# A change to a kernel

A Trainium2 kernel in raw Bass. Each change is traced through the code before it is run; then its result is given, and at the end why.

## The inputs

From the reference program:

~~~python
kernel_name = 'mk_xattn_ffn_d1_seqx_r8_46d9ff'
~~~

The reference program's inputs, by name, type and shape:

~~~text
x: float32 [64, 64, 128]
ctx_2048: float32 [64, 64, 256]
mask_BxS2_fk1: float32 [64, 64]
L0_xattn_W_src: float32 [256, 256]
L0_xattn_b_src: float32 [256]
L0_xattn_W_tgt: float32 [128, 128]
L0_xattn_b_tgt: float32 [128]
L0_xattn_W_out: float32 [128, 256]
L0_xattn_b_out: float32 [128]
L0_ffn_w_gate: float32 [352, 128]
L0_ffn_w_up: float32 [352, 128]
L0_ffn_w_down: float32 [128, 352]
~~~

## The kernel

This version passes the check below. Parts that the changes do not touch are left out, as marked.

~~~python
from contextlib import ExitStack
import concourse.bass as bass
from concourse import mybir
F32 = mybir.dt.float32
BF16 = mybir.dt.bfloat16
ALU = mybir.AluOpType
ACT = mybir.ActivationFunctionType
AX = mybir.AxisListType
P = 128
B, S, D = 64, 64, 128
C = 256
I = 352
H, HD = 8, 16
BLK = 16
TILES = 4
GT = TILES * P
NG = B * S // GT
NT = NG * TILES
PAIRS = H // 2
SUB = PAIRS - 1
IP = 384
NB_X, NB_H = D // BLK, I // BLK
WP = 88
WR = I // WP
WBLK = 2 * WR * NB_X
WALL = WBLK + IP // BLK
UNITS = NT // 2
LAST_U = UNITS - 1
D_BY_ACT = (NG - 3, NG - 2)
LAG = 7
EPS = 1e-5
BIG = 1e30
FLOOR = 1.0 + 2.0 ** -20
MAGIC = 2.0 ** 22
SIXTH_UP = (1.0 + 2.0 ** -22) / 6.0
SIX_DOWN = 6.0 * (1.0 - 2.0 ** -22)
PAD = 6e-12
TINY, TINY_UP = 1e-12, 1e-12 * (1.0 + 2.0 ** -22)
def on(g):
    return 0 <= g < NG
def evacuations():
    place = {}
    for m in range(NT + LAG + 1):
        if m % TILES == 1 and on(m // TILES + 1):
            place["x", m // TILES + 1] = len(place)
        if 0 <= m - LAG < NT:
            place["h", m - LAG] = len(place)
    return place
def xattn_ffn(nc, x, ctxT, mask_pairs, mask_rows, WsT, bkvq, WtT, WoT, bo, wg, wu, wd, out):
    with ExitStack() as ctx:
        def sb(name, shape, dt=F32):
            return ctx.enter_context(nc.sbuf_tensor(name, shape, dt))
        def sem(name):
            return ctx.enter_context(nc.semaphore(name))
# ... lines 55 to 72 left out
        mask_b = sb("mask_b", [P, NT, S])
        neg_mask = sb("neg_mask", [P, NT, S], BF16)
# ... lines 75 to 111 left out
        a_pair = ctx.enter_context(nc.psum_tensor("a_pair", [P, 2, 512], F32))
        bank = {i: ctx.enter_context(nc.psum_tensor(f"bank{i}", [P, 512], F32)) for i in (0, 1, 4, 5, 6, 7)}
# ... lines 114 to 121 left out
        ld_ws, ld_wt, ld_b, ld_o, ld_fw, ld_mb0, ld_mb = (
            sem(n) for n in ("ld_ws", "ld_wt", "ld_b", "ld_o", "ld_fw", "ld_mb0", "ld_mb"))
        out_d = [sem(f"out_d{s}") for s in range(2)]
        c_zero, c_id, c_sel, c_head, c_bk, mb_zero, v_zero, hq_zero, w_zero, nm_ok, bo_pe, bo_ok = (
            sem(n) for n in ("c_zero", "c_id", "c_sel", "c_head", "c_bk", "mb_zero", "v_zero", "hq_zero",
                             "w_zero", "nm_ok", "bo_pe", "bo_ok"))
# ... lines 128 to 131 left out
        pe_xnT, pe_k, pe_q, pe_v, pe_s, pe_mm, pe_T, pe_av, pe_rd, pe_o = (
            sem(n) for n in ("pe_xnT", "pe_k", "pe_q", "pe_v", "pe_s", "pe_mm", "pe_T", "pe_av", "pe_rd", "pe_o"))
# ... lines 134 to 136 left out
        stat2, aggr2, var2, nm2_ok, rstd2, xn2_ok, am2_ok, sc2_ok, up2_ok, iv2_ok, y2_ok, a2_ok, u2_ok, r2_ok, xq_ok = (
            sem(n) for n in ("stat2", "aggr2", "var2", "nm2_ok", "rstd2", "xn2_ok", "am2_ok", "sc2_ok", "up2_ok",
                             "iv2_ok", "y2_ok", "a2_ok", "u2_ok", "r2_ok", "xq_ok"))
        pe_x0, x0_ok, pe_t, t_ok, pe_g, pe_u, pe_dn = (
            sem(n) for n in ("pe_x0", "x0_ok", "pe_t", "t_ok", "pe_g", "pe_u", "pe_dn"))
        sg_ok, h_ok, amh_ok, ivr_ok, ivh_ok, sch_ok, yh_ok, ah_ok, uh_ok, rh_ok, hq_ok, d_ok = (
            sem(n) for n in ("sg_ok", "h_ok", "amh_ok", "ivr_ok", "ivh_ok", "sch_ok", "yh_ok", "ah_ok",
                             "uh_ok", "rh_ok", "hq_ok", "d_ok"))
        yt_ok, at_ok, ut_ok, rt_ok = (sem(n) for n in ("yt_ok", "at_ok", "ut_ok", "rt_ok"))
        hqt_ok = [sem(f"hqt_ok{t}") for t in range(2)]
        yo_ok = [sem(f"yo_ok{g}") for g in range(NG)]
        x_tiles = x.rearrange("(n p) d -> p n d", p=P)
        out_tiles = out.rearrange("(n p) d -> p n d", p=P)
        cT_halves = ctxT.rearrange("(c p) t -> p c t", p=P)
        t_place = evacuations()
        pad_ok = sem("pad_ok")
        sub_ok = sem("sub_ok")
        calm_ok = sem("calm_ok")
        pe_xh, xh_ok, pe_qh, qh_ok = sem("pe_xh"), sem("xh_ok"), sem("pe_qh"), sem("qh_ok")
        halves, half_bank = (slice(0, GT // 2), slice(GT // 2, GT)), (w0, o_bank)
        up_tile_ok, round_tile_ok = sem("up_tile_ok"), sem("round_tile_ok")
        w_thirds = (slice(0, WBLK // 2), slice(WBLK // 2, WBLK), slice(WBLK, WALL))
        def tiles(g):
            return slice(g * TILES, (g + 1) * TILES)
        def past(eng, semaphore, value):
            if value > 0:
                eng.wait_ge(semaphore, value)
        def load_pairs(eng, p, t, loaded):
            eng.dma_start(mask_b[32 * p:32 * p + 2, t, :].rearrange("b n s -> b (n s)"),
                          mask_pairs[:, t.start * S:t.stop * S]).then_inc(loaded, 16)
        block = ctx.enter_context(nc.Block())
        @block.sync
        def _(sp):
            def load_x(g):
                sp.dma_start(x_all[:, tiles(g), :], x_tiles[:, tiles(g), :]).then_inc(ld_x[g], 16)
            def load_c(g):
                past(sp, pe_v, g - 3)
                sp.dma_start(cT[g % 4][:, :, :], cT_halves[:, :, g * GT:(g + 1) * GT]).then_inc(ld_c[g], 16)
            def load_m(g):
                t = slice(g * GT, (g + 1) * GT)
                sp.dma_start(mask_bc[:, t], mask_rows[:, t].to_broadcast([P, GT])).then_inc(ld_m[g], 16)
            def store(g):
                sp.wait_ge(yo_ok[g], 1)
                sp.dma_start(out_tiles[:, tiles(g), :], y_out[g % 2][:, :, :]).then_inc(out_d[g % 2], 16)
            def store_last(part, t):
                sp.wait_ge(yo_ok[NG - 1], part)
                n = slice(NT - TILES + t.start, NT - TILES + t.stop)
                sp.dma_start(out_tiles[:, n, :], x_all[:, n, :]).then_inc(out_d[1], 16)
            load_x(0)
            load_c(0)
            sp.wait_ge(mb_zero, 1)
            for p in range(PAIRS // 2):
                load_pairs(sp, p, slice(0, TILES), ld_mb0)
            load_m(0)
            load_x(1)
            load_c(1)
            sp.wait_ge(w_zero, 2)
            sp.wait_ge(pe_xnT, 1)
            for r, w in ((0, wg), (1, wu)):
                sp.dma_start(w_all[0:WP, r * WBLK // 2:(r + 1) * WBLK // 2, :].rearrange("p (r n) k -> p r (n k)", r=WR),
                             w.rearrange("(r p) k -> p r k", p=WP)).then_inc(ld_fw, 16)
            sp.dma_start(w_all[:, WBLK:WBLK + NB_H, :].rearrange("p n k -> p (n k)"), wd).then_inc(ld_fw, 16)
            load_m(1)
            load_x(2)
            sp.dma_start(woT[:, :, :], WoT.rearrange("(c p) o -> p c o", p=P)).then_inc(ld_o, 16)
            sp.dma_start(b_out[:, 0, :], bo.to_broadcast([P, D])).then_inc(ld_o, 16)
            load_c(2)
            load_x(3)
            load_m(2)
            for g in range(3, NG):
                if g == 4:
                    sp.wait_ge(pe_av, 1)
                if g + 1 < NG:
                    load_x(g + 1)
                load_m(g)
                if g > 4:
                    sp.wait_ge(pe_av, g - 4)
                load_c(g)
            for g in range(NG - 1):
                store(g)
            store_last(1, slice(0, TILES - 1))
            store_last(2, slice(TILES - 1, TILES))
            sp.wait_ge(out_d[0], 16 * (NG // 2))
            sp.wait_ge(out_d[1], 16 * (NG // 2 + 1))
        @block.gpsimd
        def _(pool):
            def rstd1_only(g):
                pool.wait_ge(aggr1, g + 1)
                nc.gpsimd.tensor_scalar(ve1[:, tiles(g)], mv1[:, tiles(g), 1], EPS, 1.0, ALU.add, ALU.mult).then_inc(var1, 1)
                pool.wait_ge(var1, g + 1)
                nc.gpsimd.tensor_tensor(rs1[:, tiles(g)], ve1[:, tiles(g)], minus_half[:, :], ALU.pow).then_inc(rstd1, 1)
            def rstd1_of(g):
                pool.wait_ge(aggr1, g + 1)
                nc.gpsimd.tensor_scalar(ve1[:, tiles(g)], mv1[:, tiles(g), 1], EPS, 1.0, ALU.add, ALU.mult).then_inc(var1, 1)
                nc.gpsimd.tensor_scalar(nm1[:, tiles(g)], mv1[:, tiles(g), 0], -1.0, 0.0, ALU.mult, ALU.add).then_inc(nm1_ok, 1)
                pool.wait_ge(var1, g + 1)
                nc.gpsimd.tensor_tensor(rs1[:, tiles(g)], ve1[:, tiles(g)], minus_half[:, :], ALU.pow).then_inc(rstd1, 1)
                pool.wait_ge(rstd1, g + 1)
                pool.wait_ge(nm1_ok, g - 1)
                nc.gpsimd.tensor_tensor(nb1[:, tiles(g)], nm1[:, tiles(g)], rs1[:, tiles(g)], ALU.mult).then_inc(nb1_ok, 1)
            def rstd2_of(g):
                pool.wait_ge(aggr2, g + 1)
                nc.gpsimd.tensor_scalar(ve2[:, tiles(g)], mv2[:, tiles(g), 1], EPS, 1.0, ALU.add, ALU.mult).then_inc(var2, 1)
                nc.gpsimd.tensor_scalar(nm2[:, tiles(g)], mv2[:, tiles(g), 0], -1.0, 0.0, ALU.mult, ALU.add).then_inc(nm2_ok, 1)
                pool.wait_ge(var2, g + 1)
                nc.gpsimd.tensor_tensor(rs2[:, tiles(g)], ve2[:, tiles(g)], minus_half[:, :], ALU.pow).then_inc(rstd2, 1)
            def xn2_of(g):
                pool.wait_ge(rstd2, g + 1)
                pool.wait_ge(nm2_ok, g + 1)
                pool.wait_ge(x2_ok, g + 1)
                past(pool, am2_ok, g)
                past(pool, y2_ok, g)
                for j in range(TILES):
                    n = g * TILES + j
                    last = nc.gpsimd.tensor_scalar(xn2[:, j * NB_X:(j + 1) * NB_X, :].rearrange("p n k -> p (n k)"),
                                                   x_all[:, n, :], nm2[:, n:n + 1], rs2[:, n:n + 1], ALU.add, ALU.mult)
                last.then_inc(xn2_ok, 1)
            def scales2_of(g):
                pool.wait_ge(am2_ok, g + 1)
                past(pool, iv2_ok, g)
                nc.gpsimd.tensor_scalar(up2[:, :], am2[:, :], SIXTH_UP, TINY_UP, ALU.mult, ALU.max).then_inc(up2_ok, 1)
                past(pool, xq_ok, g)
                nc.gpsimd.tensor_scalar(sc2[:, :], am2[:, :], -1.0 / 6.0, -TINY, ALU.mult, ALU.min).then_inc(sc2_ok, 1)
            def weights_product(c):
                b = w_thirds[c]
                pool.wait_ge(wr_ok, c + 1)
                nc.gpsimd.tensor_tensor(w_all[:, b, :], wq_u[:, b, :],
                                        wq_nsc[:, b].unsqueeze(2).to_broadcast([P, b.stop - b.start, BLK]),
                                        ALU.mult).then_inc(wq_ok, 1)
            def add_bias(g):
                pool.wait_ge(bo_ok, 1)
                pool.wait_ge(xn_ok, g + 1)
                xs = x_all[:, tiles(g), :]
                nc.gpsimd.tensor_tensor(xs, xs, b_out[:, :, :].to_broadcast([P, TILES, D]), ALU.add).then_inc(xb_ok, 1)
            def expand_reciprocals(g):
                pool.wait_ge(rd_ok, g + 1)
                past(pool, pe_rd, g)
                nc.gpsimd.tensor_copy(rden_bc[:, :, :].rearrange("r j (h d) -> r (j h) d", d=HD),
                                      rden[:, :, :, :].rearrange("r j p e -> r (j p e)").unsqueeze(2).to_broadcast(
                                          [P, TILES * H, HD])).then_inc(rb_ok, 1)
            def y_of(g):
                pool.wait_ge(iv2_ok, g + 1)
                past(pool, r2_ok, g)
                nc.gpsimd.tensor_tensor(y2[:, :, :], xn2[:, :, :],
                                        iv2[:, :].unsqueeze(2).to_broadcast([P, TILES * NB_X, BLK]),
                                        ALU.mult).then_inc(y2_ok, 1)
            def xq_of(g):
                pool.wait_ge(r2_ok, g + 1)
                pool.wait_ge(sc2_ok, g + 1)
                nc.gpsimd.tensor_tensor(xq_all[:, tiles(g), :].rearrange("p t (n k) -> p (t n) k", k=BLK),
                                        r2[:, :, :],
                                        sc2[:, :].unsqueeze(2).to_broadcast([P, TILES * NB_X, BLK]),
                                        ALU.mult).then_inc(xq_ok, 1)
            nc.gpsimd.memset(ident[:, :], 0.0).then_inc(c_zero, 1)
            nc.gpsimd.memset(neg_ident[:, :], 0.0).then_inc(c_zero, 1)
            nc.gpsimd.memset(sel[:, :, :], 0.0).then_inc(c_zero, 1)
            nc.gpsimd.memset(minus_half[:, :], -0.5).then_inc(c_zero, 1)
            pool.wait_ge(c_zero, 4)
            nc.gpsimd.affine_select(out=ident[:, :], in_=ident[:, :], compare_op=ALU.not_equal, fill=1.0,
                                    base=0, pattern=[[-1, P]], channel_multiplier=1).then_inc(c_id, 1)
            nc.gpsimd.affine_select(out=neg_ident[:, :], in_=neg_ident[:, :], compare_op=ALU.not_equal, fill=-1.0,
                                    base=0, pattern=[[-1, P]], channel_multiplier=1).then_inc(c_id, 1)
            nc.gpsimd.affine_select(out=sel[0:2, :, :], in_=sel[0:2, :, :], compare_op=ALU.not_equal, fill=1.0,
                                    base=0, pattern=[[-1, 2], [0, S]], channel_multiplier=1).then_inc(c_id, 1)
            for s in range(2):
                nc.gpsimd.memset(val[s][:, :, :, :, :], 0.0).then_inc(v_zero, 1)
            rstd1_only(0)
            pool.wait_ge(ld_mb0, 16 * PAIRS)
            pool.wait_ge(mb_zero, 1)
            nc.gpsimd.tensor_scalar(neg_mask[:, tiles(0), :], mask_b[:, tiles(0), :], BIG, -BIG,
                                    ALU.mult, ALU.add).then_inc(nm_ok, 1)
            rstd1_only(1)
            pool.wait_ge(ld_mb, 16 * PAIRS)
            pool.wait_ge(mb_zero, 2)
            nc.gpsimd.tensor_scalar(neg_mask[:, TILES:, :], mask_b[:, TILES:, :], BIG, -BIG,
                                    ALU.mult, ALU.add).then_inc(nm_ok, 1)
            for i in range(2):
                nc.gpsimd.memset(hq[i][:, :, I:IP], 0.0).then_inc(hq_zero, 1)
                nc.gpsimd.memset(hh[i][:, :, BLK:BLK + 1], PAD).then_inc(pad_ok, 1)
            def attn_step(k):
                g1, g2, g4, g5 = k, k - 1, k - 3, k - 4
                if on(g4):
                    rstd2_of(g4)
                    xn2_of(g4)
                if on(g5):
                    xq_of(g5)
                if on(g4):
                    scales2_of(g4)
                if k == 1:
                    rstd1_of(2)
                    pool.wait_ge(wiv_ok, 1)
                    nc.gpsimd.tensor_tensor(wq_y[:, :, :], w_all[:, :, :],
                                            wq_iv[:, :].unsqueeze(2).to_broadcast([P, WALL, BLK]),
                                            ALU.mult).then_inc(wy_ok, 1)
# ... lines 331 to 348 left out
            def y_unit(u):
                i = u % 2
                pool.wait_ge(ivh_ok, u + 1)
                pool.wait_ge(h_ok, 2 * u + 2)
                past(pool, rh_ok, u - 1)
                nc.gpsimd.tensor_tensor(yh[i][:, :, :], hh[i][:, :, 0:BLK],
                                        ivh[i][:, :].unsqueeze(2).to_broadcast([P, 2 * NB_H, BLK]),
                                        ALU.mult).then_inc(yh_ok, 1)
            def h_scales(u):
                pool.wait_ge(amh_ok, u + 1)
                past(pool, hq_ok, u - 3)
                nc.gpsimd.tensor_scalar(sch[u % 4][:, :], amh[u % 2][:, :], -1.0 / 6.0, -TINY,
                                        ALU.mult, ALU.min).then_inc(sch_ok, 1)
            def hq_unit(u):
                i = u % 2
                pool.wait_ge(rh_ok, u + 1)
                pool.wait_ge(sch_ok, u + 1)
                past(pool, pe_t, t_place["h", 2 * u - 3] + 1 if u >= 2 else 0)
                nc.gpsimd.tensor_tensor(hq[i][:, :, 0:I].rearrange("p t (n k) -> p t n k", k=BLK),
                                        rh[i][:, :, :].rearrange("p (t n) k -> p t n k", t=2),
                                        sch[u % 4][:, :].rearrange("p (t n) -> p t n", t=2).unsqueeze(3).to_broadcast(
                                            [P, 2, NB_H, BLK]),
                                        ALU.mult).then_inc(hq_ok, 1)
            def y_tile(t):
                pool.wait_ge(ivh_ok, UNITS)
                pool.wait_ge(h_ok, NT)
                pool.wait_ge(rh_ok, LAST_U - 1)
                b = slice(t * NB_H, (t + 1) * NB_H)
                nc.gpsimd.tensor_tensor(yh[1][:, b, :], hh[1][:, b, 0:BLK],
                                        ivh[1][:, b].unsqueeze(2).to_broadcast([P, NB_H, BLK]), ALU.mult).then_inc(yt_ok, 1)
            def hq_tile(t):
                u = LAST_U - 1
                b = slice(t * NB_H, (t + 1) * NB_H)
                if t == 0:
                    pool.wait_ge(round_tile_ok, 1)
                else:
                    pool.wait_ge(rh_ok, u + 1)
                pool.wait_ge(sch_ok, u + 1)
                pool.wait_ge(pe_t, t_place["h", 2 * u - 3] + 1)
                nc.gpsimd.tensor_tensor(hq[u % 2][:, t, 0:I].rearrange("p (n k) -> p n k", k=BLK), rh[u % 2][:, b, :],
                                        sch[u % 4][:, b].unsqueeze(2).to_broadcast([P, NB_H, BLK]),
                                        ALU.mult).then_inc(hq_ok, 1)
            def hq_first_tile():
                pool.wait_ge(rt_ok, 1)
                pool.wait_ge(sch_ok, UNITS)
                pool.wait_ge(pe_t, t_place["h", NT - 5] + 1)
                nc.gpsimd.tensor_tensor(hq[1][:, 0, 0:I].rearrange("p (n k) -> p n k", k=BLK), rh[1][:, 0:NB_H, :],
                                        sch[LAST_U % 4][:, 0:NB_H].unsqueeze(2).to_broadcast([P, NB_H, BLK]),
                                        ALU.mult).then_inc(hqt_ok[0], 1)
# ... lines 398 to 431 left out
        def _(act):
            def normalise1(g):
                act.wait_ge(nb1_ok, g - 1)
                act.wait_ge(ld_x[g], 16)
                past(act, pe_xnT, g - 1)
                for j in range(TILES):
                    n = g * TILES + j
                    last = nc.scalar.activation(xn[g % 2][:, j, :], x_all[:, n, :], ACT.Identity,
                                                bias=nb1[:, n:n + 1], scale=rs1[:, n:n + 1])
                last.then_inc(xn_ok, 1)
            def v_evac(g):
                s = g % 2
                act.wait_ge(pe_v, g + 1)
                past(act, pe_av, g - 1)
                act.wait_ge(v_zero, 2)
                vp = (w0 if g > 0 else av_bank)[:, :].rearrange("r (t p e d) -> r t p e d", t=TILES, p=PAIRS, e=2)
                for b in range(2):
                    for e in range(2):
                        last = nc.scalar.copy(val[s][64 * e:64 * e + 64, :, b, :, HD * e:HD * (e + 1)],
                                              vp[64 * b:64 * b + 64, :, :, e, :])
                last.then_inc(v_ok, 1)
            def av_evac(g):
                act.wait_ge(pe_av, g + 1)
                past(act, updT_ok, g)
                nc.scalar.copy(updU[:, :], (av_bank if g < NG - 1 else last_av)[:, :]).then_inc(av_ok, 1)
            def xnT_evac(g):
                act.wait_ge(pe_xnT, g + 1)
                past(act, pe_o, g - 2)
                nc.scalar.copy(xnT[g % 3][:, :], w0[:, :]).then_inc(xnT_ok, 1)
            def k_evac(g, e):
                act.wait_ge(pe_k, g + 1)
                past(act, pe_s, g - 1)
                act.wait_ge(c_bk, 1)
                evac = nc.scalar.activation(k_bd[g % 2][:, e, :], w1[:, :], ACT.Identity,
                                            bias=bk_of[:, e:e + 1], scale=head_of[:, e:e + 1])
                evac.then_inc(k_ok, 1)
            def exp(g, p):
                n = g * PAIRS + p
                pr = prob[g % 2][p][:, :, :].rearrange("p j c -> p (j c)")
                if p == SUB and g < NG - 1:
                    act.wait_ge(sub_ok, g + 1)
                    nc.scalar.activation(pr, pr, ACT.Exp, scale=float(HD) ** -0.5).then_inc(p_ok, 1)
                    return
                act.wait_ge(pe_mm, g * SUB + p + 1)
                past(act, pe_T, n + 1 - 2 * PAIRS)
                past(act, sum_ok, n + 1 - 2 * PAIRS)
                nc.scalar.activation(pr, s_bank[p][:, :], ACT.Exp, scale=float(HD) ** -0.5).then_inc(p_ok, 1)
            def probT_evac(g, p):
                act.wait_ge(pe_T, g * PAIRS + p + 1)
                past(act, pe_av, g)
                nc.scalar.copy(probT[p][:, :, :].rearrange("p j c -> p (j c)"), s_bank[p][:, :]).then_inc(pT_ok, 1)
            def y2_abs(g):
                act.wait_ge(y2_ok, g + 1)
                past(act, r2_ok, g)
                nc.scalar.activation(a2[:, :, :], y2[:, :, :], ACT.Abs, scale=MAGIC).then_inc(a2_ok, 1)
            def weight_evac(c):
                act.wait_ge(w_t, c + 1)
                if c < 2:
                    nc.scalar.copy(guT[:, c, :], av_bank[:, 0:I]).then_inc(w_sb, 1)
                else:
                    nc.scalar.copy(wdT[:, :, :].rearrange("p c n -> p (c n)"), av_bank[:, 0:IP]).then_inc(w_sb, 1)
            def x0_evac():
                act.wait_ge(pe_x0, 1)
                nc.scalar.copy(xqT[0][:, :], w1[:, :]).then_inc(x0_ok, 1)
            def silu(n):
                act.wait_ge(pe_g, n + 1)
                past(act, h_ok, n - 1)
                nc.scalar.activation(sg[n % 2][:, :], gu_bank[2 * n % 3][:, 0:I], ACT.Silu).then_inc(sg_ok, 1)
            act.dma_start(b_kvq[:, :], bkvq).then_inc(ld_b, 16)
            act.dma_start(wsT[:, :, :], WsT.rearrange("(c p) o -> p c o", p=P)).then_inc(ld_ws, 16)
            act.dma_start(wtT[:, :], WtT).then_inc(ld_wt, 16)
            act.wait_ge(mb_zero, 1)
            for p in range(PAIRS // 2, PAIRS):
                load_pairs(act, p, slice(0, TILES), ld_mb0)
            act.wait_ge(c_zero, 4)
            nc.scalar.activation(warm[:, :], minus_half[:, :], ACT.Exp)
            act.wait_ge(calm_ok, 1)
            nc.scalar.copy(w_all[64:P, 0:WBLK, :], calm[64:P, 0:BLK].unsqueeze(1).to_broadcast([P - 64, WBLK, BLK])
                           ).then_inc(w_zero, 1)
            nc.scalar.copy(w_all[:, WBLK + NB_H:WALL, :], calm[:, 0:BLK].unsqueeze(1).to_broadcast([P, WALL - WBLK - NB_H, BLK])
                           ).then_inc(w_zero, 1)
            act.wait_ge(mb_zero, 2)
            for p in range(PAIRS):
                load_pairs(act, p, slice(TILES, NT), ld_mb)
            def attn_step(k):
                g1, g2, g3, g4 = k, k - 1, k - 2, k - 3
                if on(g1) and k > 1:
                    normalise1(g1)
                if 0 <= k - 6 < 3:
                    weight_evac(k - 6)
                if on(g2):
                    v_evac(g2)
                if k == 0:
                    k_evac(0, 0)
                    k_evac(0, 1)
                if on(g3):
                    av_evac(g3)
                if on(g1) and k > 0:
                    xnT_evac(g1)
                    if k == 2:
                        act.wait_ge(wy_ok, 1)
                        for b in w_thirds:
                            nc.scalar.activation(wq_a[:, b, :], wq_y[:, b, :], ACT.Abs, scale=MAGIC).then_inc(wa_ok, 1)
                    k_evac(g1, 0)
                if k == NG:
                    x0_evac()
                if on(g2):
                    exp(g2, 0)
                    exp(g2, 1)
# ... lines 541 to 557 left out
            def h_abs(u):
                act.wait_ge(yh_ok, u + 1)
                past(act, rh_ok, u)
                nc.scalar.activation(ah, yh[u % 2][:, :, :].rearrange("p (t n) k -> p t (n k)", t=2), ACT.Abs,
                                     scale=MAGIC).then_inc(ah_ok, 1)
            def xqT_evac(g):
                place = t_place["x", g]
                act.wait_ge(pe_t, place + 1)
                past(act, pe_u, (g - 1) * TILES)
                nc.scalar.copy(xqT[g % 2][:, :], t_bank[place % 2][:, :]).then_inc(t_ok, 1)
            def hT_evac(n):
                place = t_place["h", n]
                act.wait_ge(pe_t, place + 1)
                past(act, pe_dn, n - 1)
                nc.scalar.copy(hT[n % 2][:, :, :].rearrange("p c t -> p (c t)"),
                               t_bank[place % 2][:, 0:IP]).then_inc(t_ok, 1)
            def h_inverse(u):
                act.wait_ge(ivr_ok, u + 1)
                past(act, yh_ok, u - 1)
                nc.scalar.activation(ivh[u % 2][:, :], ivr[u % 2][:, :], ACT.Copy, scale=SIX_DOWN).then_inc(ivh_ok, 1)
            def abs_tile(t):
                act.wait_ge(yt_ok, t + 1)
                act.wait_ge(h_ok, NT)
                nc.scalar.activation(at_bank[t][:, 0:I], yh[1][:, t * NB_H:(t + 1) * NB_H, :].rearrange("p n k -> p (n k)"),
                                     ACT.Abs, scale=MAGIC).then_inc(at_ok, 1)
            def down_evac(g):
                act.wait_ge(pe_dn, (g + 1) * TILES)
                past(act, out_d[g % 2], 16 * (g // 2))
                nc.scalar.copy(y_out[g % 2][:, :, :].rearrange("p t d -> p (t d)"),
                               (d_bank if g == D_BY_ACT[0] else next_d)[:, :]).then_inc(d_ok, 1)
            for m in range(NT + LAG + 1):
                if m >= NT and (m - LAG - 1) % TILES == 0 and (m - LAG - 1) // TILES - 1 in D_BY_ACT:
# ... lines 590 to 613 left out
        def _(dve):
# ... lines 615 to 617 left out
            def stats(g, st, mv, st_ok, ag_ok):
                for j in range(TILES):
                    n = g * TILES + j
                    last = nc.vector.bn_stats(st[:, n, :], x_all[:, n, :])
                last.then_inc(st_ok, 1)
                dve.wait_ge(st_ok, g + 1)
                for j in range(TILES):
                    n = g * TILES + j
                    last = nc.vector.bn_aggr(mv[:, n, :], st[:, n, :])
                last.then_inc(ag_ok, 1)
            def stats1(g):
                dve.wait_ge(ld_x[g], 16)
                stats(g, st1, mv1, stat1, aggr1)
            def normalise1(g):
                dve.wait_ge(rstd1, g + 1)
                dve.wait_ge(aggr1, g + 1)
                for j in range(TILES):
                    n = g * TILES + j
                    last = nc.vector.tensor_scalar(xn[g][:, j, :], x_all[:, n, :], mv1[:, n, 0:1], rs1[:, n:n + 1],
                                                   ALU.subtract, ALU.mult)
                last.then_inc(xn_ok, 1)
            def stats2(g):
                dve.wait_ge(x2_ok, g + 1)
                stats(g, st2, mv2, stat2, aggr2)
            def q_masked(g):
                dve.wait_ge(pe_q, g + 1)
                dve.wait_ge(ld_m[g], 16)
                past(dve, pe_s, g - 1)
                nc.vector.scalar_tensor_tensor(out=q_m[g % 2][:, :], in0=w0[:, :], scalar=b_q,
                                               in1=mask_bc[:, g * GT:(g + 1) * GT],
                                               op0=ALU.add, op1=ALU.mult).then_inc(qm_ok, 1)
            def row_max(g, p):
                n = g * PAIRS + p
                dve.wait_ge(pe_s, g + 1)
                past(dve, *((sub_ok, g) if p == SUB else (pe_mm, (g - 1) * SUB + p + 1)))
                nc.vector.tensor_reduce(mx[p][:, :, :].rearrange("r j e -> r (j e)"),
                                        s_bank[p][:, :].rearrange("r (h s) -> r h s", s=S),
                                        AX.X, ALU.max).then_inc(mx_ok, 1)
            def minus_max(g):
                n = g * PAIRS + SUB
                dve.wait_ge(mx_ok, n + 1)
                past(dve, pe_T, n + 1 - 2 * PAIRS)
                past(dve, sum_ok, n + 1 - 2 * PAIRS)
                nc.vector.tensor_tensor(prob[g % 2][SUB][:, :, :].rearrange("r j (e s) -> r (j e) s", s=S),
                                        s_bank[SUB][:, :].rearrange("r (h s) -> r h s", s=S),
                                        mx[SUB][:, :, :].rearrange("r j e -> r (j e)").unsqueeze(2).to_broadcast(
                                            [P, 2 * TILES, S]),
                                        ALU.subtract).then_inc(sub_ok, 1)
            def row_sum(g, p):
                dve.wait_ge(p_ok, g * PAIRS + p + 1)
                past(dve, rd_ok, g)
                nc.vector.tensor_reduce(den[:, :, p, :], prob[g % 2][p][:, :, :].rearrange("r j (e s) -> r j e s", e=2),
                                        AX.X, ALU.add).then_inc(sum_ok, 1)
            def reciprocals(g):
                dve.wait_ge(sum_ok, (g + 1) * PAIRS)
                past(dve, rb_ok, g)
                nc.vector.reciprocal(rden[:, :, :, :], den[:, :, :, :]).then_inc(rd_ok, 1)
            def update(g):
                dve.wait_ge(av_ok, g + 1)
                dve.wait_ge(pe_rd, g + 1)
                past(dve, pe_o, g)
                nc.vector.tensor_tensor(updT[:, :], o_bank[:, :], updU[:, :], ALU.mult).then_inc(updT_ok, 1)
            def x2_add(g):
                dve.wait_ge(pe_o, g + 1)
                dve.wait_ge(xb_ok, g + 1)
                xs = x_all[:, tiles(g), :]
                nc.vector.tensor_tensor(xs, o_bank[:, :].rearrange("p (t d) -> p t d", t=TILES), xs, ALU.add).then_inc(x2_ok, 1)
            def block_max(g):
                dve.wait_ge(xn2_ok, g + 1)
                past(dve, up2_ok, g)
                past(dve, sc2_ok, g)
                nc.vector.tensor_reduce(am2[:, :], xn2[:, :, :], AX.X, ALU.max,
                                        apply_absolute_value=True).then_inc(am2_ok, 1)
            def block_reciprocal(g):
                dve.wait_ge(up2_ok, g + 1)
                past(dve, y2_ok, g)
                nc.vector.reciprocal(iv2[:, :], up2[:, :]).then_inc(iv2_ok, 1)
            def s3_round(g):
                dve.wait_ge(a2_ok, g + 1)
                dve.wait_ge(y2_ok, g + 1)
                nc.vector.scalar_tensor_tensor(out=u2[:, :, :], in0=a2[:, :, :], scalar=FLOOR * MAGIC, in1=y2[:, :, :],
                                               op0=ALU.max, op1=ALU.add).then_inc(u2_ok, 1)
                dve.wait_ge(u2_ok, g + 1)
                past(dve, xq_ok, g)
                nc.vector.scalar_tensor_tensor(out=r2[:, :, :], in0=a2[:, :, :], scalar=FLOOR * MAGIC, in1=u2[:, :, :],
                                               op0=ALU.max, op1=ALU.subtract).then_inc(r2_ok, 1)
            def k_block(g, e):
                dve.wait_ge(pe_k, g + 1)
                dve.wait_ge(k_ok, 2 * g + e)
                past(dve, pe_s, g - 1)
                nc.vector.tensor_scalar(k_bd[g % 2][:, e, :], w1[:, :], head_of[:, e:e + 1], bk_of[:, e:e + 1],
                                        ALU.mult, ALU.add).then_inc(k_ok, 1)
            def weights_maxima():
                dve.wait_ge(ld_fw, 16 * 3)
                dve.wait_ge(w_zero, 2)
                nc.vector.tensor_reduce(wq_am[:, :], w_all[:, :, :], AX.X, ALU.max,
                                        apply_absolute_value=True).then_inc(wam_ok, 1)
            def weights_scales():
                dve.wait_ge(wam_ok, 1)
                nc.vector.tensor_scalar(wq_up[:, :], wq_am[:, :], SIXTH_UP, TINY_UP, ALU.mult, ALU.max).then_inc(wup_ok, 1)
                nc.vector.tensor_scalar(wq_nsc[:, :], wq_am[:, :], -1.0 / 6.0, -TINY, ALU.mult, ALU.min).then_inc(wam_ok, 1)
                dve.wait_ge(wup_ok, 1)
                nc.vector.reciprocal(wq_iv[:, :], wq_up[:, :]).then_inc(wiv_ok, 1)
            def weights_round_up(c):
                b = w_thirds[c]
                dve.wait_ge(wy_ok, 1)
                dve.wait_ge(wa_ok, c + 1)
                nc.vector.scalar_tensor_tensor(out=wq_u[:, b, :], in0=wq_a[:, b, :], scalar=FLOOR * MAGIC,
                                               in1=wq_y[:, b, :], op0=ALU.max, op1=ALU.add).then_inc(wu_ok, 1)
            def weights_round_down(c):
                b = w_thirds[c]
                dve.wait_ge(wu_ok, c + 1)
                nc.vector.scalar_tensor_tensor(out=wq_u[:, b, :], in0=wq_a[:, b, :], scalar=FLOOR * MAGIC,
                                               in1=wq_u[:, b, :], op0=ALU.max, op1=ALU.subtract).then_inc(wr_ok, 1)
# ... lines 732 to 735 left out
            nc.vector.tensor_reduce(head_of[:, :], ident[:, :].rearrange("r (q e d) -> r e q d", e=2, d=HD),
                                    AX.XY, ALU.add).then_inc(c_head, 1)
            dve.wait_ge(c_head, 1)
            dve.wait_ge(ld_b, 16)
            nc.vector.tensor_scalar(bk_of[:, :], head_of[:, :], b_k, None, ALU.mult).then_inc(c_bk, 1)
            normalise1(0)
            for h in range(2):
                dve.wait_ge(pe_xnT if h else pe_xh, 1)
                nc.vector.tensor_copy(xnT[0][:, halves[h]], half_bank[h][:, 0:GT // 2]).then_inc(xnT_ok if h else xh_ok, 1)
            dve.wait_ge(ld_m[0], 16)
            dve.wait_ge(ld_b, 16)
            for h in range(2):
                dve.wait_ge(pe_q if h else pe_qh, 1)
                nc.vector.scalar_tensor_tensor(out=q_m[0][:, halves[h]], in0=half_bank[h][:, 0:GT // 2], scalar=b_q,
                                               in1=mask_bc[:, halves[h]],
                                               op0=ALU.add, op1=ALU.mult).then_inc(qm_ok if h else qh_ok, 1)
            def attn_step(k):
                g1, g2, g3, g4 = k, k - 1, k - 2, k - 3
                if on(g4):
                    x2_add(g4)
                    stats2(g4)
                if on(g2):
                    for p in range(PAIRS):
                        row_max(g2, p)
                        if k == 1 and p == 1:
                            normalise1(1)
                if on(g3):
                    update(g3)
                if on(g2) and k < NG:
                    minus_max(g2)
                if on(g4):
                    block_max(g4)
                if k == 1:
                    weights_maxima()
                    k_block(1, 1)
                if k == 2:
                    weights_round_up(0)
                if on(g1) and k > 0:
                    q_masked(g1)
                if k < 2:
                    stats1(k + 1)
                if k == 1:
                    weights_scales()
                if on(g2):
                    for p in range(PAIRS):
                        row_sum(g2, p)
                        if p == 0 and on(g4):
                            block_reciprocal(g4)
                    reciprocals(g2)
                elif on(g4):
                    block_reciprocal(g4)
                if k == 1:
                    dve.wait_ge(bo_pe, 1)
                    dve.wait_ge(ld_o, 32)
                    nc.vector.tensor_tensor(b_out[:, 0, :], o_bank[:, 0:D], b_out[:, 0, :], ALU.add).then_inc(bo_ok, 1)
                    stats1(3)
                if on(g1 + 2) and k > 1:
                    stats1(g1 + 2)
# ... lines 794 to 809 left out
            def h_product(n):
                u, t = n // 2, n % 2
                dve.wait_ge(sg_ok, n + 1)
                dve.wait_ge(pe_u, n + 1)
                past(dve, yh_ok, u - 1)
                nc.vector.tensor_tensor(hh[u % 2][:, t * NB_H:(t + 1) * NB_H, 0:BLK],
                                        gu_bank[(2 * n + 1) % 3][:, 0:I].rearrange("p (n k) -> p n k", k=BLK),
                                        sg[n % 2][:, :].rearrange("p (n k) -> p n k", k=BLK), ALU.mult).then_inc(h_ok, 1)
            def h_max(u):
                dve.wait_ge(h_ok, 2 * u + 2)
                dve.wait_ge(pad_ok, 2)
                past(dve, sch_ok, u - 1)
                nc.vector.tensor_reduce(amh[u % 2][:, :], hh[u % 2][:, :, :], AX.X, ALU.max,
                                        apply_absolute_value=True).then_inc(amh_ok, 1)
            def h_reciprocal(u):
                dve.wait_ge(amh_ok, u + 1)
                past(dve, ivh_ok, u - 1)
                nc.vector.reciprocal(ivr[u % 2][:, :], amh[u % 2][:, :]).then_inc(ivr_ok, 1)
            def h_round(u):
# ... lines 829 to 832 left out
                nc.vector.scalar_tensor_tensor(out=uh, in0=ah, scalar=FLOOR * MAGIC,
                                               in1=yh[i][:, :, :].rearrange("p (t n) k -> p t (n k)", t=2),
                                               op0=ALU.max, op1=ALU.add).then_inc(uh_ok, 1)
                dve.wait_ge(uh_ok, u + 1)
                past(dve, hq_ok, u - 1)
# ... lines 838 to 840 left out
            def h_round_tile(t):
# ... lines 842 to 846 left out
                nc.vector.scalar_tensor_tensor(out=uh[:, t, :], in0=ah[:, t, :], scalar=FLOOR * MAGIC,
                                               in1=yh[u % 2][:, b, :].rearrange("p n k -> p (n k)"),
                                               op0=ALU.max, op1=ALU.add).then_inc(up_tile_ok, 1)
                dve.wait_ge(up_tile_ok, t + 1)
                past(dve, hq_ok, u - 1)
                nc.vector.scalar_tensor_tensor(out=rh[u % 2][:, b, :].rearrange("p n k -> p (n k)"), in0=ah[:, t, :],
                                               scalar=FLOOR * MAGIC, in1=uh[:, t, :],
                                               op0=ALU.max, op1=ALU.subtract).then_inc(rh_ok if t else round_tile_ok, 1)
            def residual(g):
                dve.wait_ge(pe_dn, (g + 1) * TILES)
                past(dve, out_d[g % 2], 16 * (g // 2))
                nc.vector.tensor_tensor(y_out[g % 2][:, :, :], d_bank[:, :].rearrange("p (t d) -> p t d", t=TILES),
                                        x_all[:, tiles(g), :], ALU.add).then_inc(yo_ok[g], 1)
            def residual_sum(g):
                dve.wait_ge(d_ok, D_BY_ACT.index(g) + 1)
                ys = y_out[g % 2][:, :, :]
                nc.vector.tensor_tensor(ys, ys, x_all[:, tiles(g), :], ALU.add).then_inc(yo_ok[g], 1)
            def residual_last(t):
                dve.wait_ge(pe_dn, NT - TILES + t.stop)
                xs = x_all[:, NT - TILES + t.start:NT - TILES + t.stop, :]
                nc.vector.tensor_tensor(xs, last_d[t.start][:, t.start * D:t.stop * D].rearrange("p (t d) -> p t d", d=D),
                                        xs, ALU.add).then_inc(yo_ok[NG - 1], 1)
            def round_tile(t):
                b = slice(t * NB_H, (t + 1) * NB_H)
# ... lines 871 to 873 left out
                nc.vector.scalar_tensor_tensor(out=uh[:, t, :], in0=at_bank[t][:, 0:I], scalar=FLOOR * MAGIC,
                                               in1=yh[1][:, b, :].rearrange("p n k -> p (n k)"),
                                               op0=ALU.max, op1=ALU.add).then_inc(ut_ok, 1)
                dve.wait_ge(ut_ok, t + 1)
                dve.wait_ge(hq_ok, LAST_U - 1)
# ... lines 879 to 881 left out
            def hq_last_tile():
                dve.wait_ge(rt_ok, 2)
                dve.wait_ge(sch_ok, UNITS)
                dve.wait_ge(pe_t, t_place["h", NT - 5] + 1)
                nc.vector.tensor_tensor(hq[1][:, 1, 0:I].rearrange("p (n k) -> p n k", k=BLK), rh[1][:, NB_H:, :],
                                        sch[LAST_U % 4][:, NB_H:].unsqueeze(2).to_broadcast([P, NB_H, BLK]),
                                        ALU.mult).then_inc(hqt_ok[1], 1)
# ... lines 889 to 920 left out
                    block_max(NG - 1)
                if m == 17:
                    block_reciprocal(NG - 1)
                if m == 21:
                    s3_round(NG - 1)
            for g in D_BY_ACT:
                residual_sum(g)
            residual_last(slice(0, TILES - 1))
            residual_last(slice(TILES - 1, TILES))
        @block.tensor
        def _(pe):
            def bias_of_values():
                pe.wait_ge(ld_o, 32)
                pe.wait_ge(ld_b, 16)
                nc.tensor.matmul(o_bank[:, 0:D], b_v.to_broadcast([P, P]), woT[:, 1, :],
                                 start=True, stop=True).then_inc(bo_pe, 1)
            def scores(g):
                s = g % 2
                pe.wait_ge(nm_ok, 1 if g == 0 else 2)
                pe.wait_ge(c_sel, PAIRS - 1)
                past(pe, pT_ok, g * PAIRS)
                for p in range(PAIRS):
                    r = slice(32 * p, 32 * p + 2)
                    nc.tensor.matmul(s_bank[p][:, :], sel[r, :, :].rearrange("r b s -> r (b s)"),
                                     neg_mask[r, tiles(g), :].unsqueeze(2).to_broadcast([2, TILES, 2, S]),
                                     start=True, stop=False, skip_group_check=True)
                if g == 0:
                    pe.wait_ge(qh_ok, 1)
                pe.wait_ge(qm_ok, g + 1)
                pe.wait_ge(k_ok, 2 * g + 2)
                for j in range(TILES):
                    for b in range(2):
                        t = slice(j * P + b * S, j * P + (b + 1) * S)
                        for p in range(PAIRS):
                            r = slice(32 * p, 32 * p + 32)
                            last = nc.tensor.matmul(s_bank[p][64 * b:64 * b + 64, j * P:(j + 1) * P],
                                                    q_m[s][r, t], k_bd[s][r, :, t],
                                                    start=False, stop=True, skip_group_check=True)
                last.then_inc(pe_s, 1)
            def minus_max(g, p):
                pe.wait_ge(mx_ok, g * PAIRS + p + 1)
                nc.tensor.matmul(s_bank[p][:, :], neg_ident[:, :],
                                 mx[p][:, :, :].rearrange("r j e -> r (j e)").unsqueeze(2).to_broadcast([P, 2 * TILES, S]),
                                 start=False, stop=True, skip_group_check=True).then_inc(pe_mm, 1)
            def prob_transpose(g, p):
                pe.wait_ge(p_ok, g * PAIRS + p + 1)
                for j in range(TILES):
                    last = nc.tensor.transpose(s_bank[p][:, j * P:(j + 1) * P], prob[g % 2][p][:, j, :], ident[:, :])
                last.then_inc(pe_T, 1)
# ... lines 970 to 982 left out
            def spread_reciprocals(g):
                pe.wait_ge(rb_ok, g + 1)
                past(pe, x2_ok, g)
                pe.wait_ge(bo_ok, 1)
                for j in range(TILES):
                    last = nc.tensor.transpose(o_bank[:, j * P:(j + 1) * P], rden_bc[:, j, :], ident[:, :])
                last.then_inc(pe_rd, 1)
            def xn_transpose(g):
                pe.wait_ge(xn_ok, g + 1)
                past(pe, v_ok, g if g > 1 else 0)
                for j in range(TILES):
                    last = nc.tensor.transpose(w0[:, j * P:(j + 1) * P], xn[g % 2][:, j, :], ident[:, :])
                last.then_inc(pe_xnT, 1)
            def first_transpose(h):
                pe.wait_ge(xn_ok, 1)
                for j in range(2):
                    last = nc.tensor.transpose(half_bank[h][:, j * P:(j + 1) * P], xn[0][:, 2 * h + j, :], ident[:, :])
                last.then_inc(pe_xnT if h else pe_xh, 1)
            def first_queries(h):
                pe.wait_ge(ld_wt, 16)
                pe.wait_ge(xnT_ok if h else xh_ok, 1)
                nc.tensor.matmul(half_bank[h][:, 0:GT // 2], wtT[:, :], xnT[0][:, halves[h]],
                                 start=True, stop=True).then_inc(pe_q if h else pe_qh, 1)
            def k_project(g):
                pe.wait_ge(ld_ws, 16)
                pe.wait_ge(ld_c[g], 16)
                past(pe, k_ok, 2 * g)
                for c in range(2):
                    last = nc.tensor.matmul(w1[:, :], wsT[:, c, 0:D], cT[g % 4][:, c, :], start=(c == 0), stop=(c == 1))
                last.then_inc(pe_k, 1)
            def q_project(g):
                pe.wait_ge(ld_wt, 16)
                pe.wait_ge(xnT_ok, g + 1)
                nc.tensor.matmul(w0[:, :], wtT[:, :], xnT[g % 3][:, :], start=True, stop=True).then_inc(pe_q, 1)
            def v_project(g, half):
                bank = w0 if g > 0 else av_bank
                if g > 0:
                    pe.wait_ge(qm_ok, g + 1)
                for j in (2 * half, 2 * half + 1):
                    for c in range(2):
                        last = nc.tensor.matmul(bank[:, j * P:(j + 1) * P], cT[g % 4][:, c, j * P:(j + 1) * P],
                                                wsT[:, c, D:2 * D], start=(c == 0), stop=(c == 1))
                if half:
                    last.then_inc(pe_v, 1)
            def out_project(g):
                pe.wait_ge(updT_ok, g + 1)
                for j in range(TILES):
                    t = slice(j * P, (j + 1) * P)
                    nc.tensor.matmul(o_bank[:, t], xnT[g % 3][:, t], woT[:, 0, :], start=True, stop=False)
                    last = nc.tensor.matmul(o_bank[:, t], updT[:, t], woT[:, 1, :], start=False, stop=True)
                last.then_inc(pe_o, 1)
# ... lines 1034 to 1047 left out
            def x0_transpose():
                pe.wait_ge(xq_ok, 1)
                pe.wait_ge(k_ok, 2 * NG)
                for j in range(TILES):
                    last = nc.tensor.transpose(w1[:, j * P:(j + 1) * P], xq_all[:, j, :], ident[:, :])
                last.then_inc(pe_x0, 1)
            def xq_transpose(g):
                place = t_place["x", g]
                pe.wait_ge(xq_ok, g + 1)
                pe.wait_ge(pT_ok, NT)
                past(pe, t_ok, place - 1)
                for j in range(TILES):
                    last = nc.tensor.transpose(t_bank[place % 2][:, j * P:(j + 1) * P], xq_all[:, g * TILES + j, :], ident[:, :])
                last.then_inc(pe_t, 1)
# ... lines 1062 to 1078 left out
            def h_transpose(n):
                place, u = t_place["h", n], n // 2
                if u < LAST_U:
                    pe.wait_ge(hq_ok, u + 1 + (n == NT - 3))
                else:
                    pe.wait_ge(hqt_ok[n % 2], 1)
                pe.wait_ge(hq_zero, 2)
                past(pe, t_ok, place - 1)
                for c in range(3):
                    last = nc.tensor.transpose(t_bank[place % 2][:, c * P:(c + 1) * P],
                                               hq[u % 2][:, n % 2, c * P:(c + 1) * P], ident[:, :])
                last.then_inc(pe_t, 1)
# ... lines 1091 to 1109 left out
            def warm_up(count):
                for _ in range(count):
                    nc.tensor.matmul(av_bank[:, 0:P], calm[:, :], calm[:, :], start=True, stop=True)
# ... lines 1113 to 1115 left out
            def attn_step(k):
# ... lines 1117 to 1133 left out
                    xn_transpose(g1)
                    if k > 1:
                        k_project(g1)
                if k == NG:
                    x0_transpose()
                if on(g2):
                    minus_max(g2, 0)
                    minus_max(g2, 1)
                if k == 1:
                    bias_of_values()
                if on(g1) and k > 0:
                    q_project(g1)
                if on(g2):
                    minus_max(g2, 2)
                    if k == NG:
                        minus_max(g2, SUB)
                    prob_transpose(g2, 0)
                    prob_transpose(g2, 1)
                if on(g1) and k > 0:
                    v_project(g1, 0)
                if on(g2):
                    prob_transpose(g2, 2)
                if k == 1:
                    prob_transpose(0, 3)
                if on(g1) and k > 0:
                    v_project(g1, 1)
                if on(g2) and k > 1:
                    prob_transpose(g2, 3)
                if on(g3):
                    out_project(g3)
                if 0 <= k - 5 < 3:
                    weight_transpose(k - 5)
            for k in range(NG + 1):
                attn_step(k)
            gate_up(0)
            attend(NG - 1)
            for m in range(NT + LAG + 1):
                if 1 <= m < NT:
                    gate_up(m)
                if m == 1:
                    spread_reciprocals(NG - 1)
                if m == 3:
# ... lines 1176 to 1182 left out
def kernel(x, ctx_2048, mask_BxS2_fk1, L0_xattn_W_src, L0_xattn_b_src, L0_xattn_W_tgt, L0_xattn_b_tgt,
# ... lines 1184 to 1205 left out
    args = [nc.dram_tensor(f"in_{n}", a.shape, mybir.dt.from_np(a.dtype), kind="ExternalInput").ap()
            for n, a in arrays.items()]
    out = nc.dram_tensor("out_y", (B * S, D), F32, kind="ExternalOutput").ap()
# ... lines 1209 to 1212 left out
~~~

## The check

Each version is built for the chip and then run in the instruction-level simulator with its race detector on. The run must end, and the outputs must be finite and agree with the reference within bounds. A version can fail by a data race, a semaphore race, a deadlock, NaN or inf, wrong values, a read of memory that it has not written, or a refusal by the build. The simulator fills memory that was never written with NaN and refuses most reads of bytes that still belong to an earlier tile.

## Change 1, to the kernel above

~~~diff
--- before.py
+++ after.py
@@ -191,7 +191,7 @@
             load_x(1)
             load_c(1)
             sp.wait_ge(w_zero, 2)
-            sp.wait_ge(pe_xnT, 1)
+            sp.wait_ge(pe_q, 1)
             for r, w in ((0, wg), (1, wu)):
                 sp.dma_start(w_all[0:WP, r * WBLK // 2:(r + 1) * WBLK // 2, :].rearrange("p (r n) k -> p r (n k)", r=WR),
                              w.rearrange("(r p) k -> p r k", p=WP)).then_inc(ld_fw, 16)
@@ -306,10 +306,6 @@
             nc.gpsimd.tensor_scalar(neg_mask[:, tiles(0), :], mask_b[:, tiles(0), :], BIG, -BIG,
                                     ALU.mult, ALU.add).then_inc(nm_ok, 1)
             rstd1_only(1)
-            pool.wait_ge(ld_mb, 16 * PAIRS)
-            pool.wait_ge(mb_zero, 2)
-            nc.gpsimd.tensor_scalar(neg_mask[:, TILES:, :], mask_b[:, TILES:, :], BIG, -BIG,
-                                    ALU.mult, ALU.add).then_inc(nm_ok, 1)
             for i in range(2):
                 nc.gpsimd.memset(hq[i][:, :, I:IP], 0.0).then_inc(hq_zero, 1)
                 nc.gpsimd.memset(hh[i][:, :, BLK:BLK + 1], PAD).then_inc(pad_ok, 1)
@@ -450,6 +446,11 @@
                         last = nc.scalar.copy(val[s][64 * e:64 * e + 64, :, b, :, HD * e:HD * (e + 1)],
                                               vp[64 * b:64 * b + 64, :, :, e, :])
                 last.then_inc(v_ok, 1)
+            def masks():
+                act.wait_ge(ld_mb, 16 * PAIRS)
+                act.wait_ge(mb_zero, 2)
+                nc.scalar.activation(neg_mask[:, TILES:, :], mask_b[:, TILES:, :], ACT.Copy, bias=-BIG, scale=BIG
+                                     ).then_inc(nm_ok, 1)
             def av_evac(g):
                 act.wait_ge(pe_av, g + 1)
                 past(act, updT_ok, g)
@@ -519,6 +520,8 @@
                     normalise1(g1)
                 if 0 <= k - 6 < 3:
                     weight_evac(k - 6)
+                if k == 1:
+                    masks()
                 if on(g2):
                     v_evac(g2)
                 if k == 0:
@@ -766,12 +769,13 @@
                 if on(g4):
                     block_max(g4)
                 if k == 1:
-                    weights_maxima()
                     k_block(1, 1)
                 if k == 2:
                     weights_round_up(0)
                 if on(g1) and k > 0:
                     q_masked(g1)
+                if k == 1:
+                    weights_maxima()
                 if k < 2:
                     stats1(k + 1)
                 if k == 1:
@@ -1149,11 +1153,12 @@
                         minus_max(g2, SUB)
                     prob_transpose(g2, 0)
                     prob_transpose(g2, 1)
+                if on(g2) and k > 1:
+                    prob_transpose(g2, 2)
                 if on(g1) and k > 0:
                     v_project(g1, 0)
-                if on(g2):
-                    prob_transpose(g2, 2)
                 if k == 1:
+                    prob_transpose(0, 2)
                     prob_transpose(0, 3)
                 if on(g1) and k > 0:
                     v_project(g1, 1)
~~~

### Trace

1. The hunks, in order.
   - (a) SP: the wait before the `w_all` loads becomes `pe_q >= 1` instead of `pe_xnT >= 1`. It touches `w_all`, `ld_fw` and every later SP load.
   - (b) Pool: the second mask product is removed (`neg_mask[:, TILES:, :]`, the second `nm_ok` increment), with waits `ld_mb >= 64` and `mb_zero >= 2`.
   - (c) ACT: `masks()` is defined with those two waits, an activation from `mask_b` to `neg_mask`, and an `nm_ok` increment.
   - (d) ACT: `masks()` is called in `attn_step(1)` before `v_evac(0)`.
   - (e) DVE: `weights_maxima()` at k == 1 moves behind `k_block(1, 1)` and `q_masked(1)`. It touches `w_all`, `wq_am`, `wam_ok`.
   - (f) PE: for k > 1 `prob_transpose(g2, 2)` goes before `v_project(g1, 0)`. For k == 1 it stays after it.

2. Hunk (a). The first `pe_q` increment is in `first_queries(1)`: `.then_inc(pe_q if h else pe_qh, 1)`. It needs `ld_wt`, issued by ACT, and `xnT_ok >= 1`, which DVE gives after `normalise1(0)` and `pe_xnT >= 1`. `normalise1(0)` needs `ld_x[0]`, issued at the top of SP, and `rstd1` from Pool's `rstd1_only(0)`. Could any of this need a load that SP now holds back, such as `load_m(1)`, `load_x(2)` or `woT`? The printed producers do not: DVE copies `xnT[0]` before it waits for `ld_m[0]`, and `load_m(0)` stands above the changed wait. PE's opening calls are left out in part. The printed chain closes without later SP work.

3. Does the wait for `pe_xnT` protect bytes of `w_all`? The printed writers before the loads are ACT's two copies, and `sp.wait_ge(w_zero, 2)` stays. `pe_q` is incremented by PE alone, first with `first_queries(1)`, which itself follows `pe_xnT`. The order is therefore stronger than before.

4. Hunk (e). On DVE, `q_masked(1)` waits for `pe_q >= 2` and `ld_m[1] >= 16`. SP issues `load_m(1)` after the three weight loads, with no wait on `wam_ok` in between. `pe_q = 2` comes from `q_project(1)`, which needs ACT's `xnT_evac(1)`. That needs `pe_xnT >= 2` from `xn_transpose(1)`, hence `xn_ok >= 2` from DVE's `normalise1(1)`, issued inside the row_max loop earlier in the same step. None needs `weights_maxima`.

5. The readers of the maxima: `weights_scales()` still waits for `wam_ok >= 1` and stands after `stats1(2)`. Pool's k == 1 code runs `rstd1_of(2)` first, needing `aggr1 >= 3` from `stats1(2)`, then `wiv_ok >= 1`. DVE reaches both without Pool's weight product. ACT needs `wy_ok` only at k == 2. The data order `ld_fw >= 48`, `w_zero >= 2`, reduce is inside the moved function, so the move is ordered.

6. Hunk (f). `prob_transpose(g, 2)` waits for `p_ok >= 4g + 3`. At k = 2, g2 = 1, that is 7; at k = 7, g2 = 6, it is 27. `exp(g, 2)` needs `pe_mm >= 3g + 3`, and `minus_max(g2, 2)` is already issued on PE. Could ACT need `v_project(g1, 0)` first? The first half increments nothing; only the second half gives `pe_v`, and the old order already placed `prob_transpose(g2, 2)` before that half. No new cycle can form, even with ACT's unseen lines.

7. Does `prob_transpose(g2, 2)` lose cover from the `qm_ok` wait in `v_project`? It overwrites `s_bank[2]`, last read by `exp(g2, 2)`, which its own `p_ok` wait covers; DVE's `row_max` read of that bank precedes `mx_ok`, which `minus_max` waited for. `v_project` writes `w0`, a different tensor. At k = 1 the order is `v_project(1, 0)`, `prob_transpose(0, 2)`, `prob_transpose(0, 3)`, as before. At k = NG, `on(g1)` is false and the order does not change.

8. Hunk (c), the operand. `mask_b` is fp32 SBUF, `neg_mask` bf16 SBUF, and ACT can access both. The Trainium skill's page on ScalarE activation LUTs gives `func(scale * in + bias)` as one fused multiply-add. A mask of 1 gives BIG - BIG = 0, a mask of 0 gives -BIG. The values match the Pool form, and both waits for input bytes moved along with it.

9. Hunks (b) to (d), the counter. Before, Pool gave both increments: tile group 0 first, then the rest, on one queue, the second after waits. Now increment A is Pool's (`neg_mask[:, tiles(0), :]`) and increment B is ACT's (`neg_mask[:, TILES:, :]`). PE reads with `pe.wait_ge(nm_ok, 1 if g == 0 else 2)`. Can B meet the wait for 1 before A has happened?

10. ACT's waits before B, in order: `mb_zero >= 1`, `c_zero >= 4`, `calm_ok`, `mb_zero >= 2`, then `k_evac(0, 0)` and `k_evac(0, 1)` with `pe_k >= 1` and `c_bk >= 1`. At k = 1 `normalise1` is skipped (it asks k > 1), then come `ld_mb >= 64` and `mb_zero >= 2`. The four `ld_mb` loads are issued by ACT itself and do not wait for `ld_mb0`.

11. Does one of these imply A? A stands on Pool after `rstd1_only(0)` and `ld_mb0 >= 64`. `c_zero` is incremented above it. `c_bk` follows DVE's `c_head`, reading `ident`, also above it. `pe_k = 1` comes from `k_project(0)`, waiting for `ld_ws` and `ld_c[0]`. Even if PE issues the first transposes or queries before it, those need only `rstd1` number 1, incremented before A. Nothing printed makes ACT wait for A; the Trainium skill's overview says engines synchronize only through semaphores.

12. Could B instead be forced after PE's wait in `scores(0)`? ACT waits for no `pe_s` or `pe_mm` before `masks()`; `exp(0, 0)` is later. `scores(0)` further needs `k_ok >= 2` after its `nm_ok` wait, but that is ACT's own earlier output. B is therefore unordered both with A and with PE's wait for 1. If the `ld_mb0` loads finish late, B raises `nm_ok` to 1 and PE streams `neg_mask[r, tiles(0), :]` before Pool wrote it.

13. With usual timing A may well land first, giving right numbers. The flaw then remains as a wait for 1 that either engine's increment can meet. For g >= 1, the wait for 2 needs both increments and is sound.

14. Weighing: the weight-load wait, the moved maxima and the PE reorder close. The fault met first is `pe.wait_ge(nm_ok, 1)` in `scores(0)`, whose two increments now come from Pool and ACT without an order. A data race on tile group 0 of `neg_mask` is the consequence on some schedules, but the ambiguous semaphore exists on every one. The forecast is a semaphore race on `nm_ok`.

Verdict before the run: it fails with a semaphore race (chance of passing: 8 in 100).

### Result

The version failed with a semaphore race.

~~~text
SemaphoreRace: PE (I-2461) waits for semaphore $142 nm_ok >= 1, which can be met by Pool (I-138) (incremented it to 1) and also by Activation (I-647) (incremented it to 2): on hardware the wait may pass after either.
~~~

## Trying a fix

Steps 9 to 12 found it: PE I-2461 is the wait for `nm_ok >= 1` in `scores(0)`. Pool I-138 is increment A, to 1; Activation I-647 is increment B in `masks()`, to 2. The repair must order B after A, which a wait in `masks()` does.

~~~diff
--- before.py
+++ after.py
@@ -448,4 +448,5 @@
                 last.then_inc(v_ok, 1)
             def masks():
+                act.wait_ge(nm_ok, 1)
                 act.wait_ge(ld_mb, 16 * PAIRS)
                 act.wait_ge(mb_zero, 2)
~~~

Only Pool can meet ACT's new wait, since B follows it on ACT. B is then ordered after the increment that PE's wait for 1 counts. Pool reaches A through `rstd1_only(0)` and `ld_mb0 >= 64`; ACT issues its two `ld_mb0` loads in its opening code, so the printed lines show no cycle. The wait for 2 still needs both writers. The remaining risk is a second fault in the moved weight work, hidden until now or resting on left-out lines. Chance of passing: 88 in 100.

The patched version passed the check.

The run confirms that no race, deadlock or wrong value remains in the simulator; the patched version was not run on a chip. The patch cures the fault and gives up one overlap: ACT's mask product now waits for Pool's first product. "The repair must order B after A" is too strong: ordering B after PE's wait for 1, or giving B its own semaphore, would also do. No other printed place needs mending.

## Why change 1 failed

The deciding rule: an increment that a wait for a count does not count is safe when it is ordered after that wait, or after the increments that the wait counted. Change 1 left ACT's increment with neither.

In the kernel before the change the same wait was sound: both increments came from Pool, and each Q7 core finishes its share of one instruction before starting the next, so the first product completes first.

The overview page says engines synchronize only through semaphores, so a chip could be harmed: with late `ld_mb0` loads, PE could read group 0 of `neg_mask` unwritten. That schedule is not run.

The trace in hindsight. Steps 9 to 12 decided it. Recounted: `PAIRS` is 4, so the wait is `ld_mb >= 64` and `prob_transpose(g, 2)` waits for `p_ok` at 7 for g = 1 and 27 for g = 6; `SUB` is 3, so `exp(g, 2)` waits for `pe_mm >= 3g + 3`. The patched version keeps all the hunks of change 1, which settles for the simulator the deadlock doubts of steps 2 to 6 and the values of step 8. Steps 2, 6 and 11 touched left-out PE and ACT lines. The second effect named in steps 12 and 14, the data race on group 0, is closed in the patched version, since only Pool's increment can be the first of `nm_ok`.

To carry over. When one of several increments of a semaphore moves to another engine, check every wait below the full count: if an increment that the wait does not count can meet it in place of one that it counts, and is ordered neither after that wait nor after the increments that it counts, the partial count no longer says which bytes are ready.
